# A change to a kernel

A Trainium2 kernel in raw Bass. Each change is traced through the code before it is run; then its result is given, and at the end why.

## The inputs

The reference program's inputs, by name, type and shape:

~~~text
x: float32 [2, 512, 128]
ctx_768: float32 [2, 154, 96]
L0_attn_w_attn: float32 [128, 384]
L0_attn_w_proj: float32 [128, 128]
L0_attn_lambda_q1: float32 [4]
L0_attn_lambda_q2: float32 [4]
L0_attn_lambda_k1: float32 [4]
L0_attn_lambda_k2: float32 [4]
L0_attn_gamma: float32 [8]
L0_xattn_Wq: float32 [128, 1024]
L0_xattn_Wk: float32 [96, 1024]
L0_xattn_Wv: float32 [96, 1024]
L0_xattn_Wo: float32 [1024, 128]
L0_xattn_bo: float32 [128]
L0_ffn_Wr: float32 [128, 8]
L0_ffn_br: float32 [8]
L0_ffn_Wi: float32 [8, 128, 512]
L0_ffn_bi: float32 [8, 512]
L0_ffn_Wg: float32 [8, 128, 512]
L0_ffn_bg: float32 [8, 512]
L0_ffn_Wo: float32 [8, 512, 128]
L0_ffn_bo: float32 [8, 128]
L0_ffn_gamma: float32 [8, 128]
L0_ffn_beta: float32 [8, 128]
~~~

## The kernel

This version passes the check below. Parts that the changes do not touch are left out, as marked.

~~~python
from contextlib import ExitStack
import numpy as np
import concourse.bass as bass
from concourse import mybir
F32 = mybir.dt.float32
F32R = mybir.dt.float32r
BF16 = mybir.dt.bfloat16
I32 = mybir.dt.int32
ALU = mybir.AluOpType
ACT = mybir.ActivationFunctionType
AX = mybir.AxisListType
P = 128
NB, TB, D = 2, 512, 128
T = NB * TB
QT, NT = TB // P, T // P
HD = 4
SH = D // HD
GH = 4
NG = SH // GH
STEPS = NB * NG
# ... lines 21 to 27 left out
XH, XD, KC, DE = 16, 64, 154, 96
XCOLS = XH * KC
XT = -(-XCOLS // P)
XPAD = XT * P
HPC = 3
XCH = -(-XH // HPC)
FOLD_RING = [6, 7, 5, 4]
# ... lines 35 to 44 stand in the diff
V_GROUPS = -(-XT // 3)
NE, F = 8, 512
FT = F // P
MAX_SLOTS = [(3, (0, 1)), (3, (2, 3)), (0, (0, 1, 2, 3)), (2, (0, 1)), (2, (2, 3)), (1, (0, 1, 2, 3))]
ROWS_SLOT = 2
SLOTS = len(MAX_SLOTS)
SLOT_AT = {0: 0, 1: 1, 3: 2, 4: 3, 6: 4, 8: 5}
PAIRS = 8
# ... lines 53 to 55 left out
SCORE_UNITS = []
for _h in (0, 2):
    SCORE_UNITS += [(0, (_h,)), (1, (_h,)), (0, (_h + 1,)), (1, (_h + 1,)), (2, (_h, _h + 1))]
UNITS = len(SCORE_UNITS)
DIAGONAL_DONE = [SCORE_UNITS.index((0, (_h,))) + 1 for _h in range(GH)]
# ... lines 61 to 70 stand in the diff
for _i in range(-2, STEPS - 2):
# ... lines 72 to 77 stand in the diff
for _k in range(XT):
    _banks = [h // HPO for h in segments(_k)]
    OUTPUT_RUNS.append([(_banks.index(c), _banks.count(c), c) for c in sorted(set(_banks))])
OUTPUT_LAST = [max(k for k in range(XT) if c in [h // HPO for h in segments(k)]) for c in range(XOB)]
def decoder_layer(nc, A, out):
    ctx = ExitStack()
    with ctx:
        def sb(name, shape, dt=F32):
            return ctx.enter_context(nc.sbuf_tensor(name, shape, dt))
        def sem(name):
            return ctx.enter_context(nc.semaphore(name))
# ... lines 89 to 97 left out
        ident = cut(columns, 0, P)
# ... lines 99 to 110 left out
        x_tok = sb("x_tok", [P, NT, D])
        scaled_proj = sb("scaled_proj", [P, D])
        lam = sb("lam", [P, 8])
        small = sb("small", [P, 6, NT * XH])
# ... lines 115 to 124 left out
        stacks = sb("stacks", [P, 4, 2, TB], BF16)
# ... lines 126 to 147 left out
        wqT = sb("wqT", [P, XH // 2, D])
        attn = wqT[:, :, :].rearrange("p a b -> p (a b)").rearrange("p (s i c) -> p s i c", s=STEPS, i=QT)
# ... lines 150 to 152 left out
        turned = [outputs[:, T + TB * b:T + TB * (b + 1)] for b in range(NB)]
        attn_rms = outputs[:, 0:T].rearrange("p (n c) -> p n c", n=NT)
# ... lines 155 to 160 left out
        x1 = sb("x1", [P, NT, D])
# ... lines 162 to 166 left out
        x1T = sb("x1T", [P, 2, T], F32R)
# ... lines 168 to 182 left out
        xneg_rows = sb("xneg_rows", [32, NB, TB], BF16)
        rec = small[:, 5, 0:2 * XH].rearrange("p (n h) -> p n h", n=2)
        duo = [ctx.enter_context(nc.psum_tensor(f"duo{n}", [P, 2, TB], F32)) for n in range(2)]
        bank = [duo[n // 2][:, n % 2, :] for n in range(4)]
        bank += [ctx.enter_context(nc.psum_tensor(f"bank{n}", [P, TB], F32))[:, :] for n in range(4, 8)]
        scratch = nc.dram_tensor("scratch", [NB * D * COMBOS, 2, TB], BF16, kind="Internal").ap()
        S = {n: sem(n) for n in (
# ... lines 190 to 192 left out
            "xproj_taken", "final_ready", "head_inv_done", "head_scaled", "head_done", "qk_ready", "v_ready",
            "v_copied", "high_ready", "parts_ready", "kt_ready", "kt_copied", "fold_ready", "fold_high",
            "fold_low", "max_ready", "slot_free", "neg_high", "neg_low", "rows_ready", "rows_copied",
            "st_ready", "exp_done", "masked", "v_staged", "pv_done", "ot_copied", "otr_done", "head_taken",
            "vb_ready", "vb_copied", "attn_ready", "attnT_ready", "attnT_copied", "proj_ready", "x1_ready",
            "x1T_ready", "x1T_high", "x1T_low", "dve_step", "lam_exp", "lam_in", "xmax_ready", "xmax_taken",
            "xneg_done", "xrows_ready", "xrows_copied", "xst_ready", "xexp_done", "xpv_ready", "xnorm_done",
            "xtr_ready", "xtr_copied", "xproj_ready", "x2_ready", "x2T_ready", "x2T_high", "x2T_low",
# ... lines 201 to 207 stand in the diff
        w_loaded = [sem(f"w_loaded{n}") for n in range(2)]
        block = ctx.enter_context(nc.Block())
        def has(n):
            return 0 <= n < STEPS
        BODIES = range(-2, STEPS + 2)
        def turned_pair(i):
            return (i - 3) // 2 if i >= 3 and i % 2 else None
        def turn_home(i):
# ... lines 216 to 221 stand in the diff
            sp.dma_start(xT[:, 0:TB], A["xT"][:, 0:TB]).then_inc(S["loaded_x"], 16)
            sp.dma_start(xT[:, TB:T], A["xT"][:, TB:T]).then_inc(S["loaded_x1"], 16)
            sp.dma_start(ctx_pad[0:DE, :, P:P + KC], A["ctxT"]).then_inc(S["loaded_cross"], 16)
            sp.dma_start(wk, A["wk"]).then_inc(S["loaded_cross"], 16)
            rows = scratch.rearrange("(b p c) o t -> b o p c t", b=NB, c=COMBOS)
            sp.wait_ge(S["consts_ready"], 2)
            def write(b, o, first, step, n, source, done):
                sp.dma_start(rows[b, o][:, first:first + step * (n - 1) + 1:step, :],
                             source.unsqueeze(1).broadcast_to([P, n, TB])).then_inc(done, 16)
            for b in range(NB):
                for o, source in enumerate((zeros_b, ones_b)):
                    write(b, o, SHIFT_ROW, 1, SHIFT_ROWS, source, S["written0"])
            sp.dma_start(wqT[:, :, :], A["wqT"].rearrange("(a p) d -> p a d", p=P)).then_inc(S["loaded_wq"], 16)
            def write_parts(b):
                sp.wait_ge(S["parts_ready"], 4 * (b + 1))
                for o, table in enumerate((Q_ROWS, K_ROWS)):
# ... lines 238 to 253 left out
            sp.wait_ge(S["written0"], writes + 16 * 2 * NB)
# ... lines 255 to 257 left out
            for i in BODIES:
# ... lines 259 to 264 left out
                if has(i + 3):
                    if i > 0:
                        sp.wait_ge(S["st_ready"], UNITS * i)
# ... lines 268 to 275 left out
            sp.wait_ge(S["st_ready"], UNITS * STEPS)
# ... lines 277 to 290 left out
            sp.wait_ge(S["v_staged"], STEPS)
# ... lines 292 to 294 left out
            sp.wait_ge(S["xpv_ready"], NT * XOB)
# ... lines 296 to 302 left out
        def _(act):
# ... lines 304 to 310 left out
            for b in range(NB):
                act.wait_ge(S["v_ready"], b + 1)
                nc.scalar.copy(v_all[:, b * NG:(b + 1) * NG, :, :].rearrange("p g j d -> p j g d"),
                               bank[4 + b].rearrange("p (j g d) -> p j g d", j=QT, g=NG)).then_inc(S["v_copied"], 1)
            act.dma_start(x_tok[:, :, :], A["x"].rearrange("(n p) d -> p n d", p=P)).then_inc(S["loaded_tok"], 16)
            act.dma_start(wo[:, :, :], A["wo"].rearrange("(k p) d -> p k d", p=P)).then_inc(S["loaded_tok"], 16)
            act.dma_start(gamma_beta[:, :], A["gamma_beta"]).then_inc(S["loaded_tok"], 16)
            for n in range(XH // 2):
# ... lines 319 to 321 left out
                for half in range(2):
                    own = slice(XD * half, XD * (half + 1))
                    nc.scalar.copy(kT[own, 2 * n + half, :], bank[FOLD_RING[n % 4]][own, 0:NB * KC]).then_inc(S["kt_copied"], 1)
            act.wait_ge(S["lam_in"], 1)
            nc.scalar.activation(lam[:, 2:4], lam[:, 0:2], ACT.Exp).then_inc(S["lam_exp"], 1)
            for n in range(NB * XCH):
                b, c = divmod(n, XCH)
                to, w = fold_heads(0, b, c)
                act.wait_ge(S["fold_ready"], n + 1)
                nc.scalar.activation(to, bank[FOLD_RING[n % 4]][:, 0:w * KC].rearrange("p (h s) -> p h s", h=w), ACT.Copy,
                                     scale=0.125).then_inc(S["fold_high"], 1)
            def copy_cross_v(n):
                b, g = divmod(n, V_GROUPS)
# ... lines 335 to 354 stand in the diff
                    act.wait_ge(S["otr_done"], pair - 1)
                nc.scalar.copy(out_t[pair % 2][:, :], bank[6]).then_inc(S["ot_copied"], 1)
            for i in BODIES:
                pair = turned_pair(i)
                if has(i):
                    if i >= 2:
                        act.wait_ge(S["pv_done"], i - 1)
                    if pair is not None:
                        take_out(pair)
                    for u, (part, heads) in enumerate(SCORE_UNITS):
                        act.wait_ge(S["st_ready"], UNITS * i + u + 1)
                        source = bank[EXP_RING[(UNITS * i + u) % 3]]
                        if part < 2:
                            to = pr[i % 2][:, heads[0], TB * part:TB * (part + 1)]
                        else:
                            to = pr[i % 2][:, heads[0]:heads[0] + 2, 2 * TB:HEAD_COLS]
                            source = source.rearrange("p (h t) -> p h t", h=2)
                        nc.scalar.activation(to, source, ACT.Exp).then_inc(S["exp_done"], 1)
                        beside(i, u)
# ... lines 374 to 390 stand in the diff
                    act.wait_ge(S["xpv_ready"], QT * XOB * b)
                for k in range(XT):
                    act.wait_ge(S["xst_ready"], XT * b + k + 1)
                    nc.scalar.activation(xprobs[:, k, :], bank[SCORE_RING[(XT * b + k) % 3]],
                                         ACT.Exp).then_inc(S["xexp_done"], 1)
                    if b == 0 and k == TURN_AT:
                        copy_turned(1)
                    if b == 0 and k == X1T_AT:
                        copy_x1T(1)
                    if b == 1 and k == X2T_AT:
                        copy_x2T(0)
                for t in range(QT):
                    n = QT * b + t
                    for half in range(2):
                        act.wait_ge(S["xtr_ready"], 2 * n + half + 1)
                        nc.scalar.copy(xattnT[:, n % 2, 4 * half:4 * half + 4, :],
# ... lines 407 to 409 left out
            act.wait_ge(S["xpv_ready"], NT * XOB)
# ... lines 411 to 428 left out
            for half in range(2):
                act.wait_ge(S["coefT_ready"], half + 1)
                nc.scalar.copy(coefT[half], bank[6 + half][0:2 * NE, :]).then_inc(S["coefT_copied"], 1)
            to = out.rearrange("(n p) d -> p n d", p=P)
            for half in range(2):
                own = slice(half * QT, (half + 1) * QT)
                act.wait_ge(S["final_ready"], half + 1)
                act.dma_start(to[:, own, :], weighted[:, own, :]).then_inc(S["stored"], 16)
        @block.gpsimd
        def _(pool):
# ... lines 439 to 442 left out
            for n, (region, value) in enumerate(pads):
                nc.gpsimd.memset(region, value).then_inc(S["pads_ready"], 1)
                pool.wait_ge(S["pads_ready"], n + 1)
            for n, (region, value) in enumerate(((ones_b, 1.0), (zeros_b, 0.0))):
# ... lines 447 to 450 left out
            pool.wait_ge(S["v_copied"], NB)
            for i in range(STEPS):
                if i >= 2:
                    pool.wait_ge(S["pv_done"], i - 1)
                at = 16 * (i % 2)
                nc.gpsimd.tensor_copy(v_now[:, i % 2, :, :, at:at + 8],
                                      v_all[:, i, :, :].rearrange("p j (h d) -> p j h d", h=2)).then_inc(S["v_staged"], 1)
                for h in range(GH):
                    pool.wait_ge(S["exp_done"], UNITS * i + DIAGONAL_DONE[h])
# ... lines 460 to 465 stand in the diff
                if e >= 2:
                    pool.wait_ge(S["up_ready"], 4 * FT * (e - 1))
                for m in range(2):
# ... lines 469 to 473 left out
            def residual(e, half):
                n = 2 * e + half
                if half == 0:
                    pool.wait_ge(S[f"rows_loaded{e % 2}"], 16 * (e // 2 + 1))
                    nc.gpsimd.tensor_tensor(rows_e[:, e % 2, 1, :], rows_e[:, e % 2, 1, :], rows_e[:, e % 2, 1, :],
                                            ALU.add).then_inc(S["rows2_ready"], 1)
                    pool.wait_ge(S["rows2_ready"], e + 1)
                if n >= 2:
                    pool.wait_ge(S["down_taken"], n - 1)
                nc.gpsimd.tensor_tensor(xres[:, half, :].rearrange("p (n d) -> p n d", n=QT),
                                        x2d[:, half * QT:(half + 1) * QT, :],
                                        rows_e[:, e % 2, 1:2, :].broadcast_to([P, QT, D]),
                                        ALU.add).then_inc(S["xres_ready"], 1)
            def accumulate(e):
                pool.wait_ge(S["weighted_ready"], e + 1)
                for half in range(2):
# ... lines 490 to 492 left out
                    nc.gpsimd.tensor_tensor(acc[:, own, :], x2[:, own, :] if e == 0 else acc[:, own, :],
                                            weighted[:, own, :], ALU.add).then_inc(S["acc_done"], 1)
            split(0)
            pool.wait_ge(S["xst_ready"], NB * XT)
            pool.wait_ge(S["xpv_ready"], NT * XOB)
# ... lines 498 to 510 left out
        def _(dve):
            count = [0]
            def link(ins):
                count[0] += 1
                ins.then_inc(S["dve_step"], 1)
                dve.wait_ge(S["dve_step"], count[0])
            def rsqrt(y, v, tmp):
                link(nc.vector.tensor_scalar(tmp.bitcast(I32), v.bitcast(I32), 1, None, ALU.logical_shift_right))
                link(nc.vector.tensor_scalar(y.bitcast(I32), tmp.bitcast(I32), -1.0, float(0x5F3759DF),
                                             ALU.mult, ALU.add))
                for _ in range(3):
                    link(nc.vector.tensor_tensor(tmp, y, y, ALU.mult))
                    link(nc.vector.scalar_tensor_tensor(out=tmp, in0=tmp, scalar=-0.5, in1=v, op0=ALU.mult, op1=ALU.mult))
                    link(nc.vector.scalar_tensor_tensor(out=y, in0=tmp, scalar=1.5, in1=y, op0=ALU.add, op1=ALU.mult))
            def statistics(src, tiles, mv, stats):
                for t in range(tiles):
                    ins = nc.vector.bn_stats(stats[:, t, :], src[:, t, :])
                    if t == tiles - 1:
                        link(ins)
                for t in range(tiles):
# ... lines 531 to 547 stand in the diff
                    own = slice(b * TB, (b + 1) * TB)
                    n = 2 * b + o
                    dve.wait_ge(S["high_ready"], n + 1)
                    link(nc.vector.scalar_tensor_tensor(out=rest[:, o, :], in0=bank[n], scalar=[0.25, 1.0][o],
                                                        in1=parts[:, o, 0, own], op0=ALU.mult, op1=ALU.subtract))
# ... lines 553 to 557 left out
            nc.vector.tensor_scalar(bgh[:, :, :], bg, 0.5, None, ALU.mult).then_inc(S["bgh_ready"], 1)
            lv = lambdas
            link(nc.vector.tensor_tensor(small[:, 0, 0:8].rearrange("p (a d) -> p a d", a=2), lv[:, :, 0, :],
                                         lv[:, :, 1, :], ALU.mult))
            nc.vector.tensor_reduce(lam[:, 0:2], small[:, 0, 0:8].rearrange("p (a d) -> p a d", a=2), AX.X,
                                    ALU.add).then_inc(S["lam_in"], 1)
            link(nc.vector.tensor_scalar(scaled_proj[:, :], w_proj, gamma_col, 1.0 - LAMBDA_INIT,
                                         ALU.mult, ALU.mult))
            dve.wait_ge(S["lam_exp"], 1)
            link(nc.vector.tensor_tensor(lam[:, 4:5], lam[:, 3:4], lam[:, 2:3], ALU.subtract))
            link(nc.vector.tensor_scalar(lam[:, 5:6], lam[:, 4:5], -LAMBDA_INIT, None, ALU.add))
# ... lines 569 to 579 left out
            def head_math(pair, home):
# ... lines 581 to 585 left out
                nc.vector.tensor_scalar(odd, odd, lam[:, 5:6], None, ALU.mult).then_inc(S["head_scaled"], 1)
                dve.wait_ge(S["head_scaled"], pair + 1)
                nc.vector.tensor_tensor(head_val[:, :, :], o[:, :, 0:8],
                                        head_inv[:, :].unsqueeze(2).broadcast_to([P, 2 * QT * GH, 8]),
                                        ALU.mult).then_inc(S["head_taken"], 1)
                val = head_val[:, :, :].rearrange("p (m two e) d -> p two e m d", two=2, e=2)
                dve.wait_ge(S["head_taken"], pair + 1)
                nc.vector.tensor_tensor(attn[:, 2 * pair:2 * pair + 2, :, :].rearrange("p s i (h d) -> p s (i h) d", h=2),
                                        val[:, 0], val[:, 1], ALU.add).then_inc(S["head_done"], 1)
# ... lines 595 to 599 left out
            def take_slot(i, n):
                s = i + 2
                home = duo[RING.index(("max", SLOTS * s + n)) % 2]
# ... lines 603 to 606 left out
                dve.wait_ge(S["max_ready"], SLOTS * s + n + 1)
# ... lines 608 to 613 left out
                nc.vector.tensor_reduce(neg_max[:, s % 2, heads[0]:heads[-1] + 1, qt], source, AX.X, ALU.max,
                                        negate=True).then_inc(S["slot_free"], 1)
            def body(i):
                pair = turned_pair(i)
                for u in range(UNITS):
                    if has(i + 2) and u in SLOT_AT:
                        take_slot(i, SLOT_AT[u])
                        if i == -2:
# ... lines 622 to 635 stand in the diff
                    s = i + 2
                    m = neg_max[:, s % 2, :, :]
                    dve.wait_ge(S["slot_free"], SLOTS * (s + 1))
                    nc.vector.tensor_copy(neg_maxb[:, s % 2, 0, :, :], m).then_inc(S["neg_high"], 1)
# ... lines 640 to 673 stand in the diff
                n, c = divmod(m, XCH)
                t = n % QT
                w = min(HPC, XH - HPC * c)
                ring = MAX_RING[n // QT]
                if m == QT * XCH:
                    dve.wait_ge(S["xrows_ready"], 1)
                dve.wait_ge(S["xmax_ready"], m + 1)
                nc.vector.tensor_reduce(xneg[:, t, HPC * c:HPC * c + w],
                                        bank[ring[m % QT_CHUNKS % len(ring)]][:, 0:w * KC].rearrange("p (h s) -> p h s", s=KC),
                                        AX.X, ALU.max, negate=True).then_inc(S["xmax_taken"], 1)
                if c == XCH - 1:
                    dve.wait_ge(S["xmax_taken"], m + 1)
                    link(nc.vector.tensor_copy(xnegb[:, t, 0, :], xneg[:, t, :]))
                    nc.vector.tensor_tensor(xnegb[:, t, 1, :], xneg[:, t, :], xnegb[:, t, 0, :],
# ... lines 688 to 697 stand in the diff
            link(ins)
            low_part(1)
            for b in range(NB):
                for t in range(QT):
# ... lines 702 to 704 left out
                    for k in range(XT):
                        if k in OUTPUT_LAST:
                            c = OUTPUT_LAST.index(k)
                            w = min(HPO, XH - HPO * c)
                            own = slice(HPO * c, HPO * c + w)
# ... lines 710 to 712 left out
                            nc.vector.tensor_tensor(xattn[:, n % 2, :].rearrange("p (h d) -> p h d", h=XH)[:, own, :],
                                                    o[:, :, 0:64],
                                                    rec[:, n % 2, own].unsqueeze(2).broadcast_to([P, w, 64]),
                                                    ALU.mult).then_inc(S["xnorm_done"], 1)
                        if b == 0 and k in VALUE_MAX:
                            take_maximum(QT_CHUNKS + XCH * t + VALUE_MAX.index(k))
                own = slice(b * QT, (b + 1) * QT)
                dve.wait_ge(S["xproj_ready"], QT * (b + 1))
                nc.vector.tensor_tensor(x2[:, own, :], bank[b].rearrange("p (n d) -> p n d", n=QT),
                                        x1[:, own, :], ALU.add).then_inc(S["xproj_taken"], 1)
                dve.wait_ge(S["xproj_taken"], b + 1)
                layer_norm(x2[:, own, :], x2[:, own, :], QT).then_inc(S["x2_ready"], 1)
# ... lines 725 to 755 left out
            stats = small[:, 0, 0:6 * NT].rearrange("p (n c) -> p n c", c=6)
            mv = small[:, 1, 0:2 * NT].rearrange("p (n c) -> p n c", c=2)
            v, y, tmp = small[:, 2, 0:NT], small[:, 3, 0:NT], small[:, 4, 0:NT]
            def gated(e, half, f):
# ... lines 760 to 763 left out
                nc.vector.scalar_tensor_tensor(out=hidden[half][:, f, :], in0=gate[:, f, :], scalar=1.0,
                                               in1=gelu[:, f, :], op0=ALU.add, op1=ALU.mult).then_inc(S["hidden_done"], 1)
            def take(e, half):
# ... lines 767 to 771 left out
                nc.vector.tensor_tensor(r[:, own, :], bank[4 + half].rearrange("p (n d) -> p n d", n=QT),
                                        xres[:, half, :].rearrange("p (n d) -> p n d", n=QT),
                                        ALU.add).then_inc(S["down_taken"], 1)
# ... lines 775 to 779 left out
            def apply(e, own, done):
                link(nc.vector.tensor_tensor(row[:, 0, own], y[:, own], coef[:, own, NE + e], ALU.mult))
                nc.vector.scalar_tensor_tensor(out=coef[:, own, e], in0=mv[:, own, 0], scalar=-1.0, in1=row[:, 0, own],
                                               op0=ALU.mult, op1=ALU.mult).then_inc(S["coef_ready"], 1)
# ... lines 784 to 795 left out
            dve.wait_ge(S["xtr_ready"], 2 * NT)
            nc.vector.tensor_scalar(x2d, x2, 2.0, None, ALU.mult).then_inc(S["applied"], 1)
# ... lines 798 to 825 left out
            for half, own in enumerate(halves):
# ... lines 827 to 829 left out
                layer_norm(weighted[:, own, :], weighted[:, own, :], QT).then_inc(S["final_ready"], 1)
        @block.tensor
        def _(pe):
# ... lines 833 to 846 left out
            for n in range(XH // 2):
                if n >= 4:
                    pe.wait_ge(S["kt_copied"], 2 * (n - 3))
                elif n == 2:
                    pe.wait_ge(S["v_copied"], NB)
                nc.tensor.matmul(bank[FOLD_RING[n % 4]][:, 0:NB * KC], wk[:, n * P:(n + 1) * P],
# ... lines 853 to 855 left out
            def fold_chunk(n):
# ... lines 857 to 859 left out
                for m, h in enumerate(range(XH)[FOLD_HEADS[c]]):
                    ins = nc.tensor.matmul(bank[FOLD_RING[n % 4]][:, m * KC:(m + 1) * KC],
                                           wqT[:, h // 2, :], kT[:, h, b * KC:(b + 1) * KC],
                                           start=True, stop=True)
                ins.then_inc(S["fold_ready"], 1)
            for n in range(NB * XCH - len(FOLD_AT)):
# ... lines 866 to 868 left out
            pe.wait_ge(S["parts_ready"], 8)
            pe.wait_ge(S["v_copied"], NB)
            pe.wait_ge(S["pads_ready"], 10)
# ... lines 872 to 878 stand in the diff
                qt, heads = MAX_SLOTS[n]
                home, w = duo[g % 2], (qt + 1) * P
                if n == 0:
                    pe.wait_ge(stack_loaded[b], 16 * (s // 4 + 1))
                    pe.wait_ge(alone_loaded[b], 16 * GH * (s // 4 + 1))
                two_before_taken(g)
                each = TB // w if qt < 2 else 1
                for m, h in enumerate(heads):
                    to, at = home[:, m // each, :], w * (m % each)
                    nc.tensor.matmul(to[:, at:at + w], stacks[:, b, 0, qt * P:(qt + 1) * P], k_alone[b][:, h, 0:w],
                                     start=(at == 0), stop=False, skip_group_check=True)
                for m in range(len(heads) // each):
                    to = home[:, m, 0:each * w].rearrange("p (h t) -> p h t", h=each)[:, :, qt * P:w]
                    ins = nc.tensor.matmul(to, identb[:, :], maskb[:, :].unsqueeze(1).broadcast_to([P, each, P]),
# ... lines 893 to 901 left out
            def score_unit(i, u):
# ... lines 903 to 905 left out
                if u == 0 and i == 0:
                    pe.wait_ge(S["fold_low"], NB * XCH)
                n = UNITS * i + u
                part, heads = SCORE_UNITS[u]
                if n >= 3:
                    pe.wait_ge(S["exp_done"], n - 2)
                to = bank[EXP_RING[n % 3]]
                for m, h in enumerate(heads):
                    for j, t, k, col in EXP_PARTS[part]:
                        at = col + m * TB // 2
# ... lines 916 to 919 left out
            def values(s, blocks):
                pe.wait_ge(S["masked"], GH * (s + 1))
                pe.wait_ge(S["exp_done"], UNITS * (s + 1))
                pe.wait_ge(S["v_staged"], s + 1)
                if s % 2 == 0 and s:
                    pe.wait_ge(S["ot_copied"], s // 2)
                for n in blocks:
                    j, t, k, col = VALUE_BLOCKS[n]
                    for h in range(GH):
                        ins = nc.tensor.matmul(bank[6][32 * h:32 * h + 32, t * P:(t + k) * P], v_now[:, s % 2, j, h // 2, :],
                                               pr[s % 2][:, h, col:col + k * P], start=(n == 0 and s % 2 == 0),
                                               stop=(n == len(VALUE_BLOCKS) - 1), skip_group_check=True)
                if n == len(VALUE_BLOCKS) - 1:
                    ins.then_inc(S["pv_done"], 1)
            def turn_pair(i, pair):
# ... lines 935 to 937 left out
                elif i < STEPS:
                    pe.wait_ge(S["rows_copied"], STEPS)
# ... lines 940 to 943 left out
            def body(i):
                pair = turned_pair(i)
                for u in range(UNITS):
                    if has(i + 2) and u in SLOT_AT:
                        max_slot(i, SLOT_AT[u])
                        if i == -2:
                            fold_chunk(FOLD_AT[SLOT_AT[u]])
                    if i == STEPS - 2 and SLOT_AT.get(u) == ROWS_SLOT:
                        pe.wait_ge(S["slot_free"], SLOTS * STEPS)
                        turn_rows(STEPS - 1, bank[3])
                    if has(i):
                        score_unit(i, u)
                    if pair is not None and u == TURN_TICK:
                        turn_pair(i, pair)
                    if has(i - 1) and u in VALUE_TICKS:
                        values(i - 1, VALUE_TICKS[u])
                    beside(i, u)
            def cross_value_group(n):
                b, g = divmod(n, V_GROUPS)
# ... lines 963 to 971 stand in the diff
                        at = max(P + k * P - KC * h, 0)
                        h = min(h, XH - 1)
                        ins = nc.tensor.matmul(to[:, 130 * m + 65 * s:130 * m + 65 * s + 65],
                                               ctx_pad[:, b, at:at + P],
                                               wv[:, h, :], start=True, stop=True)
                ins.then_inc(S["vb_ready"], 1)
            def turn_outputs(b):
# ... lines 979 to 997 stand in the diff
                w = min(HPC, XH - HPC * c) * KC
                ring = MAX_RING[n // QT]
                if m % QT_CHUNKS >= len(ring):
# ... lines 1001 to 1040 stand in the diff
                    pe.wait_ge(S["xrows_copied"], n // QT + 1)
                for half in range(2):
                    pe.wait_ge(S["xnorm_done"], XOB * (n + 1))
                    if n:
# ... lines 1045 to 1047 left out
                    for k in range(4):
                        ins = nc.tensor.transpose(bank[6 + half][:, k * P:(k + 1) * P],
                                                  xattn[:, n % 2, (4 * half + k) * P:(4 * half + k + 1) * P], ident)
                    ins.then_inc(S["xtr_ready"], 1)
            def cross_projection(n):
                pe.wait_ge(S["xtr_copied"], 2 * n + 2)
                to = bank[n // QT]
                for k in range(XH // 2):
                    ins = nc.tensor.matmul(to[:, (n % QT) * D:(n % QT + 1) * D], xattnT[:, n % 2, k, :], wo[:, k, :],
# ... lines 1057 to 1063 left out
            for b in range(NB):
                for k in range(XT):
                    m = XT * b + k
                    if k == 0:
                        pe.wait_ge(S["xrows_copied"], b + 1)
                        pe.wait_ge(S["x1T_low"], b + 1)
                        if b:
                            pe.wait_ge(S["xnorm_done"], QT * XOB * b)
                        else:
                            pe.wait_ge(S["exp_done"], UNITS * STEPS)
                    if m >= 3:
                        pe.wait_ge(S["xexp_done"], m - 2)
                    to = bank[SCORE_RING[m % 3]]
# ... lines 1077 to 1091 left out
                if b == 0:
                    pe.wait_ge(S["vb_copied"], NB * V_GROUPS)
                    pe.wait_ge(S["x1T_low"], NB)
                pe.wait_ge(S["xexp_done"], XT * (b + 1))
                for t in range(QT):
                    n = QT * b + t
                    started, done = [], OUTPUT_LAST
                    for k in range(XT):
                        for first, heads, c in OUTPUT_RUNS[k]:
                            if c not in started and n:
                                pe.wait_ge(S["xnorm_done"], XOB * (n - 1) + c + 1)
                            at = 65 * (segments(k)[first] % HPO)
# ... lines 1104 to 1120 left out
            def up(e, half):
# ... lines 1122 to 1124 left out
                for f in range(FT):
                    cols = slice(f * P, (f + 1) * P)
                    n = (2 * e + half) * FT + f
                    for m in range(2):
                        to = bank[2 * (f % 2) + m]
# ... lines 1130 to 1151 left out
            pe.wait_ge(S["xnorm_done"], NT * XOB)
            pe.wait_ge(S["x2T_low"], 1)
            for e in range(NE):
# ... lines 1155 to 1157 left out
                else:
                    turn_x2(1)
                    pe.wait_ge(S["x2T_copied"], NB)
                    pe.wait_ge(S["xnorm_done"], NT * XOB)
# ... lines 1162 to 1165 left out
                    pe.wait_ge(S["x2T_low"], NB)
# ... lines 1167 to 1218 left out
~~~

## The check

Each version is built for the chip and then run in the instruction-level simulator with its race detector on. The run must end, and the outputs must be finite and agree with the reference within bounds. A version can fail by a data race, a semaphore race, a deadlock, NaN or inf, wrong values, a read of memory that it has not written, or a refusal by the build. The simulator fills memory that was never written with NaN and refuses most reads of bytes that still belong to an earlier tile.

## Change 1, to the kernel above

~~~diff
--- before.py
+++ after.py
@@ -35,10 +35,11 @@
 FOLD_HEADS = [slice(HPC * c, min(HPC * (c + 1), XH)) for c in range(XCH)]
 HPO = 7
 XOB = -(-XH // HPO)
-MAX_RING, SCORE_RING = [[3, 4, 2], [1, 2]], [2, 3, 4]
-NORM_BANK = [2, 5]
+MAX_RING, SCORE_RING = [[1, 2], [1, 2]], [2, 3, 4]
+NORM_BANK = 5
+ROWS_BANK = [5, 7]
 VALUE_MAX = [3, 6, 9, 12, 15, 18]
-TURN_AT, PROJ_AT, X1T_AT = 4, 6, 15
+TURN_AT, PROJ_AT, X1T_AT = 9, 12, 19
 X2T_AT = 14
 XTR_AT, XPROJ_AT = 6, 13
 QT_CHUNKS = QT * XCH
@@ -61,10 +62,12 @@
 EXP_RING = [4, 5, 7]
 HEAD_COLS = 10 * P
 FOLD_AT = {n: NB * XCH - SLOTS + n for n in range(SLOTS)}
-V_AT = [{2: 0, 5: 1, 8: 2}, {5: 3, 7: 4, 9: 5}]
-MAX_TICK = 4
-MAX_EARLY = UNITS - MAX_TICK
-V_BESIDE_MAX = {MAX_EARLY + 1 + 2 * n: 6 + n for n in range(NB * V_GROUPS - 6)}
+ROOTS_BODY = 10
+NORM_AT = {(11, 7): 0, (12, 7): 1, (13, 9): 2}
+V_AT = {STEPS - 2: {3: 0, 5: 1, 7: 2, 9: 3}, STEPS - 1: {1: 4, 3: 5, 6: 6, 8: 7},
+        STEPS: {0: 8, 3: 9, 5: 10, 8: 11}, STEPS + 1: {1: 12, 2: 13}}
+CHUNK_TICKS = [(STEPS - 2, u) for u in range(3, UNITS)] + [(STEPS - 1, u) for u in range(UNITS)] + [(STEPS, u) for u in range(7)]
+CHUNK_AT = {at: m for m, at in enumerate(CHUNK_TICKS)}
 VALUE_BLOCKS = sorted((j, t, k, TB * part + col) for part, blocks in enumerate(EXP_PARTS) for j, t, k, col in blocks)
 TURN_SLOT = sum(1 for t in SLOT_AT if t < TURN_TICK)
 RING = []
@@ -72,6 +75,9 @@
     RING += [("max", SLOTS * (_i + 2) + n) for n in range(SLOTS)]
     if _i >= 3 and _i % 2:
         RING.insert(len(RING) - SLOTS + TURN_SLOT, ("turn", (_i - 3) // 2))
+    for (_b, _u), _n in NORM_AT.items():
+        if _b == _i:
+            RING.insert(len(RING) - sum(1 for t in SLOT_AT if t > _u), ("norm", _n))
 def segments(k):
     return [h for h in range(XH) if h * KC < (k + 1) * P and (h + 1) * KC > k * P]
 OUTPUT_RUNS = []
@@ -201,7 +207,7 @@
             "x2T_copied", "split_done", "up_ready", "gelu_done", "tanh_done", "hidden_done", "down_ready",
             "down_taken", "logits_ready", "gate_exp_in", "gate_exp", "xres_ready", "weighted_ready", "acc_done",
             "applied", "coef_ready", "coefT_ready", "coefT_copied", "corr_ready", "stored", "bgh_ready",
-            "rows2_ready")}
+            "rows2_ready", "squared", "roots_ready", "proj_added")}
         alone_loaded = [sem(f"alone_loaded{n}") for n in range(4)]
         stack_loaded = [sem(f"stack_loaded{n}") for n in range(4)]
         shift_loaded = [sem(f"shift_loaded{n}") for n in range(4)]
@@ -216,6 +222,16 @@
             if i < STEPS - 2:
                 return duo[RING.index(("turn", turned_pair(i))) % 2][:, 0, :]
             return bank[3] if i < STEPS else bank[7]
+        def attn_flat(b):
+            return wqT[:, :, :].rearrange("p a b -> p (a b)")[:, b * TB:(b + 1) * TB]
+        def scale_heads(engine, b, t):
+            roots = small[:, 3, 0:NG * QT * 2].rearrange("p (s i h) -> p s i h", s=NG, i=QT)
+            return engine.tensor_tensor(
+                attn_rms[:, b * QT + t, :].rearrange("p (g h d) -> p g h d", g=NG, h=2),
+                attn[:, b * NG:(b + 1) * NG, t, :].rearrange("p g (h d) -> p g h d", h=2),
+                roots[:, :, t, :].unsqueeze(3).broadcast_to([P, NG, 2, 8]), ALU.mult)
+        def norm_home(n, b):
+            return bank[NORM_BANK] if b else duo[RING.index(("norm", n)) % 2][:, 0, :]
         @block.sync
         def _(sp):
             sp.dma_start(w_attn, A["w_attn"]).then_inc(S["loaded_x"], 16)
@@ -335,20 +351,20 @@
                 w = min(3, XT - 3 * g)
                 act.wait_ge(S["vb_ready"], n + 1)
                 nc.scalar.copy(vblock[:, b, 3 * g:3 * g + w, :],
-                               bank[n % 2][:, 0:130 * w].rearrange("p (k c) -> p k c", k=w)).then_inc(S["vb_copied"], 1)
+                               bank[0][:, 0:130 * w].rearrange("p (k c) -> p k c", k=w)).then_inc(S["vb_copied"], 1)
             def copy_turned(b):
                 act.wait_ge(S["attnT_ready"], b + 1)
-                nc.scalar.copy(turned[b], bank[NORM_BANK[b]]).then_inc(S["attnT_copied"], 1)
+                nc.scalar.copy(turned[b], norm_home(0, b)).then_inc(S["attnT_copied"], 1)
             def copy_x1T(b):
                 act.wait_ge(S["x1T_ready"], b + 1)
-                nc.scalar.copy(x1T[:, 0, b * TB:(b + 1) * TB], bank[NORM_BANK[b]]).then_inc(S["x1T_high"], 1)
+                nc.scalar.copy(x1T[:, 0, b * TB:(b + 1) * TB], norm_home(2, b)).then_inc(S["x1T_high"], 1)
             def beside(i, u):
-                if i >= STEPS - 2:
-                    n = V_AT[i - STEPS + 2].get(u)
-                    if n is not None:
-                        copy_cross_v(n)
-                    if (i, u) == (STEPS - 1, 1):
-                        copy_turned(0)
+                if (i, u) == (11, 8):
+                    copy_turned(0)
+                if (i, u) == (14, 0):
+                    copy_x1T(0)
+                if i in V_AT and u in V_AT[i]:
+                    copy_cross_v(V_AT[i][u])
             def take_out(pair):
                 act.wait_ge(S["pv_done"], 2 * pair + 2)
                 if pair >= 2:
@@ -374,17 +390,15 @@
                 else:
                     if pair is not None:
                         take_out(pair)
-                    if i == STEPS:
-                        copy_x1T(0)
+                    for u in range(UNITS):
+                        beside(i, u)
             def copy_max_rows(b):
                 act.wait_ge(S["xrows_ready"], b + 1)
-                nc.scalar.copy(xneg_rows[:, b, :], bank[7][0:32, 0:TB // 2].bitcast(BF16)).then_inc(S["xrows_copied"], 1)
+                nc.scalar.copy(xneg_rows[:, b, :], bank[ROWS_BANK[b]][0:32, 0:TB // 2].bitcast(BF16)).then_inc(S["xrows_copied"], 1)
             def copy_x2T(b):
                 act.wait_ge(S["x2T_ready"], b + 1)
                 nc.scalar.copy(x2T[:, b * TB:(b + 1) * TB], bank[6 + b]).then_inc(S["x2T_copied"], 1)
                 nc.scalar.copy(x2Tr[:, 0, b * TB:(b + 1) * TB], bank[6 + b]).then_inc(S["x2T_high"], 1)
-            for n in V_BESIDE_MAX.values():
-                copy_cross_v(n)
             for b in range(NB):
                 copy_max_rows(b)
                 if b:
@@ -460,6 +474,14 @@
                     blocks = pr[i % 2][:, h, 0:TB].rearrange("p (j t) -> p j t", j=QT)
                     nc.gpsimd.affine_select(out=blocks, in_=blocks, compare_op=ALU.is_ge, fill=0.0, base=0,
                                             pattern=[[0, QT], [1, P]], channel_multiplier=-1).then_inc(S["masked"], 1)
+                if i == ROOTS_BODY - 1:
+                    pool.wait_ge(S["head_done"], NG // 2)
+                    nc.gpsimd.tensor_tensor(turned[0], attn_flat(0), attn_flat(0), ALU.mult).then_inc(S["squared"], 1)
+                if i == ROOTS_BODY:
+                    pool.wait_ge(S["roots_ready"], 1)
+                    for t in range(QT):
+                        ins = scale_heads(nc.gpsimd, 0, t)
+                    ins.then_inc(S["attn_ready"], 1)
             def split(e):
                 n = e % 2
                 pool.wait_ge(w_loaded[n], 16 * (e // 2 + 1))
@@ -531,17 +553,24 @@
                     ins = nc.vector.bn_aggr(mv[:, t, :], stats[:, t, :])
                     if t == tiles - 1:
                         link(ins)
-            def layer_norm(dst, src, tiles):
+            def norm_space(tiles):
+                mv = small[:, 1, 0:2 * tiles].rearrange("p (n c) -> p n c", c=2)
                 stats = small[:, 0, 0:6 * tiles].rearrange("p (n c) -> p n c", c=6)
-                mv = small[:, 1, 0:2 * tiles].rearrange("p (n c) -> p n c", c=2)
-                v, y, tmp = small[:, 2, 0:tiles], small[:, 3, 0:tiles], small[:, 4, 0:tiles]
-                statistics(src, tiles, mv, stats)
+                return (mv, stats) + tuple(small[:, n, 0:tiles] for n in (2, 3, 4))
+            def norm_roots(tiles):
+                mv, _, v, y, tmp = norm_space(tiles)
                 link(nc.vector.tensor_scalar(v, mv[:, :, 1], LN_EPS, None, ALU.add))
                 rsqrt(y, v, tmp)
+            def normalise(dst, src, tiles):
+                mv, _, _, y, _ = norm_space(tiles)
                 for t in range(tiles):
                     ins = nc.vector.tensor_scalar(dst[:, t, :], src[:, t, :], mv[:, t, 0:1], y[:, t:t + 1],
                                                   ALU.subtract, ALU.mult)
                 return ins
+            def layer_norm(dst, src, tiles):
+                statistics(src, tiles, *norm_space(tiles)[0:2])
+                norm_roots(tiles)
+                return normalise(dst, src, tiles)
             nc.vector.memset(kT, 0.0).then_inc(S["zeroed"], 1)
             for b in range(NB):
                 for o in range(2):
@@ -622,14 +651,20 @@
                             fold_low(FOLD_AT[SLOT_AT[u]])
                     if i == STEPS - 2 and SLOT_AT.get(u) == ROWS_SLOT:
                         copy_rows(STEPS - 1, bank[3])
-                    if (i, u) == (STEPS - 2, 3):
-                        head_rms(0)
-                    if (i, u) == (STEPS - 1, 3):
-                        first_norm(0)
-                    if (i, u) == (STEPS, 2):
+                    if (i, u) == (ROOTS_BODY, 5):
+                        head_roots(0)
+                    if (i, u) == (12, 9):
+                        first_add(0)
+                    if (i, u) == (13, 0):
+                        statistics(x1[:, 0:QT, :], QT, *norm_space(QT)[0:2])
+                    if (i, u) == (13, 3):
+                        norm_roots(QT)
+                    if (i, u) == (13, 6):
+                        normalise(x1[:, 0:QT, :], x1[:, 0:QT, :], QT).then_inc(S["x1_ready"], 1)
+                    if (i, u) == (14, 1):
                         low_part(0)
-                    if i == STEPS and u >= MAX_TICK:
-                        take_maximum(u - MAX_TICK)
+                    if (i, u) in CHUNK_AT:
+                        take_maximum(CHUNK_AT[i, u])
                     if pair is not None and u == TURN_TICK:
                         head_math(pair, turn_home(i))
                 if has(i + 2):
@@ -640,34 +675,34 @@
                     dve.wait_ge(S["neg_high"], s + 1)
                     nc.vector.tensor_tensor(neg_maxb[:, s % 2, 1, :, :], m, neg_maxb[:, s % 2, 0, :, :],
                                             ALU.subtract).then_inc(S["neg_low"], 1)
-            def head_rms(b):
-                dve.wait_ge(S["head_done"], NG // 2 * (b + 1))
+            def head_roots(b):
                 heads = NG * QT * 2
-                own = slice(b * NG, (b + 1) * NG)
                 ms, v, y, tmp = (small[:, n, 0:heads] for n in (1, 2, 3, 4))
-                flat = wqT[:, :, :].rearrange("p a b -> p (a b)")[:, b * TB:(b + 1) * TB]
-                link(nc.vector.tensor_tensor(turned[b], flat, flat, ALU.mult))
+                if b:
+                    dve.wait_ge(S["head_done"], NG // 2 * (b + 1))
+                    link(nc.vector.tensor_tensor(turned[b], attn_flat(b), attn_flat(b), ALU.mult))
+                else:
+                    dve.wait_ge(S["squared"], 1)
                 link(nc.vector.tensor_reduce(ms, turned[b].rearrange("p (n d) -> p n d", d=8), AX.X, ALU.add))
                 link(nc.vector.tensor_scalar(v, ms, 0.125, RMS_EPS, ALU.mult, ALU.add))
                 rsqrt(y, v, tmp)
-                roots = y.rearrange("p (s i h) -> p s i h", s=NG, i=QT)
-                for t in range(QT):
-                    ins = nc.vector.tensor_tensor(
-                        attn_rms[:, b * QT + t, :].rearrange("p (g h d) -> p g h d", g=NG, h=2),
-                        attn[:, own, t, :].rearrange("p g (h d) -> p g h d", h=2),
-                        roots[:, :, t, :].unsqueeze(3).broadcast_to([P, NG, 2, 8]), ALU.mult)
-                ins.then_inc(S["attn_ready"], 1)
-            def first_norm(b):
+                if b:
+                    for t in range(QT):
+                        ins = scale_heads(nc.vector, b, t)
+                    ins.then_inc(S["attn_ready"], 1)
+                else:
+                    nc.vector.tensor_copy(lam[:, 6:7], lam[:, 5:6]).then_inc(S["roots_ready"], 1)
+            def first_add(b):
                 own = slice(b * QT, (b + 1) * QT)
                 if b == 0:
                     dve.wait_ge(S["loaded_tok"], 48)
                 dve.wait_ge(S["proj_ready"], b + 1)
-                link(nc.vector.tensor_tensor(x1[:, own, :], bank[NORM_BANK[b]].rearrange("p (n d) -> p n d", n=QT),
-                                             x_tok[:, own, :], ALU.add))
-                layer_norm(x1[:, own, :], x1[:, own, :], QT).then_inc(S["x1_ready"], 1)
+                nc.vector.tensor_tensor(x1[:, own, :], norm_home(1, b).rearrange("p (n d) -> p n d", n=QT),
+                                        x_tok[:, own, :], ALU.add).then_inc(S["proj_added"], 1)
+                dve.wait_ge(S["proj_added"], b + 1)
             def low_part(b):
                 dve.wait_ge(S["x1T_high"], b + 1)
-                nc.vector.tensor_tensor(x1T[:, 1, b * TB:(b + 1) * TB], bank[NORM_BANK[b]],
+                nc.vector.tensor_tensor(x1T[:, 1, b * TB:(b + 1) * TB], norm_home(2, b),
                                         x1T[:, 0, b * TB:(b + 1) * TB].bitcast(F32),
                                         ALU.subtract).then_inc(S["x1T_low"], 1)
             def take_maximum(m):
@@ -688,10 +723,9 @@
                                             ALU.subtract).then_inc(S["xneg_done"], 1)
             for i in BODIES:
                 body(i)
-            for m in range(MAX_EARLY, QT_CHUNKS):
-                take_maximum(m)
-            head_rms(1)
-            first_norm(1)
+            head_roots(1)
+            first_add(1)
+            layer_norm(x1[:, QT:NT, :], x1[:, QT:NT, :], QT).then_inc(S["x1_ready"], 1)
             dve.wait_ge(S["x1T_ready"], NB)
             for t in range(NT):
                 ins = nc.vector.tensor_tensor(x1[:, t, :], x1[:, t, :], bo_bc, ALU.add)
@@ -872,7 +906,10 @@
             def two_before_taken(g):
                 if g >= 2:
                     kind, n = RING[g - 2]
-                    pe.wait_ge(S["slot_free"] if kind == "max" else S["head_taken"], n + 1)
+                    if kind == "norm":
+                        pe.wait_ge([S["attnT_copied"], S["proj_added"], S["x1T_low"]][n], 1)
+                    else:
+                        pe.wait_ge(S["slot_free"] if kind == "max" else S["head_taken"], n + 1)
             def max_slot(i, n):
                 s = i + 2
                 g, b = RING.index(("max", SLOTS * s + n)), s % 4
@@ -963,9 +1000,10 @@
                 if n == 0:
                     pe.wait_ge(S["loaded_wv"], 16)
                     pe.wait_ge(S["slot_free"], SLOTS * STEPS)
-                if n >= 2:
-                    pe.wait_ge(S["vb_copied"], n - 1)
-                to = bank[n % 2]
+                    pe.wait_ge(S["x1T_low"], 1)
+                else:
+                    pe.wait_ge(S["vb_copied"], n)
+                to = bank[0]
                 for m, k in enumerate(range(3 * g, min(3 * g + 3, XT))):
                     for s in range(2):
                         h = segments(k)[0] + s
@@ -979,19 +1017,25 @@
                 pe.wait_ge(S["attn_ready"], b + 1)
                 if b:
                     pe.wait_ge(S["exp_done"], UNITS * STEPS)
+                else:
+                    two_before_taken(RING.index(("norm", 0)))
                 for t in range(QT):
-                    ins = nc.tensor.transpose(bank[NORM_BANK[b]][:, t * P:(t + 1) * P], attn_rms[:, b * QT + t, :], ident)
+                    ins = nc.tensor.transpose(norm_home(0, b)[:, t * P:(t + 1) * P], attn_rms[:, b * QT + t, :], ident)
                 ins.then_inc(S["attnT_ready"], 1)
             def project(b):
                 pe.wait_ge(S["attnT_copied"], b + 1)
+                if b == 0:
+                    two_before_taken(RING.index(("norm", 1)))
                 for t in range(QT):
-                    ins = nc.tensor.matmul(bank[NORM_BANK[b]][:, t * D:(t + 1) * D], turned[b][:, t * P:(t + 1) * P],
+                    ins = nc.tensor.matmul(norm_home(1, b)[:, t * D:(t + 1) * D], turned[b][:, t * P:(t + 1) * P],
                                            scaled_proj[:, :], start=True, stop=True)
                 ins.then_inc(S["proj_ready"], 1)
             def turn_x1(b):
                 pe.wait_ge(S["x1_ready"], b + 1)
+                if b == 0:
+                    two_before_taken(RING.index(("norm", 2)))
                 for t in range(QT):
-                    ins = nc.tensor.transpose(bank[NORM_BANK[b]][:, t * P:(t + 1) * P], x1[:, b * QT + t, :], ident)
+                    ins = nc.tensor.transpose(norm_home(2, b)[:, t * P:(t + 1) * P], x1[:, b * QT + t, :], ident)
                 ins.then_inc(S["x1T_ready"], 1)
             def max_chunk(m):
                 n, c = divmod(m, XCH)
@@ -1001,40 +1045,33 @@
                     pe.wait_ge(S["xmax_taken"], m - len(ring) + 1)
                 elif m == QT_CHUNKS:
                     pe.wait_ge(S["xmax_taken"], m)
-                elif m == 0:
-                    pe.wait_ge(S["exp_done"], UNITS * STEPS)
+                else:
+                    pe.wait_ge(S["slot_free"], SLOTS * STEPS)
                     pe.wait_ge(S["x1T_low"], 1)
                 nc.tensor.matmul(bank[ring[m % QT_CHUNKS % len(ring)]][:, 0:w], x1T[:, 0, n * P:(n + 1) * P],
                                  fold[:, 0, n // QT, HPC * KC * c:HPC * KC * c + w],
                                  start=True, stop=True).then_inc(S["xmax_ready"], 1)
-            def beside(i, u):
-                if i == STEPS - 1 and u == 1:
-                    turn_outputs(0)
-                if i == STEPS - 1 and u == 3:
-                    project(0)
-                if i in (STEPS - 2, STEPS - 1) and u in V_AT[i - STEPS + 2]:
-                    cross_value_group(V_AT[i - STEPS + 2][u])
-                if i == STEPS and u == 1:
-                    turn_x1(0)
-                if i == STEPS and u >= MAX_TICK:
-                    max_chunk(u - MAX_TICK)
-            for i in BODIES:
-                body(i)
             def max_rows_of(b):
                 pe.wait_ge(S["xneg_done"], QT * (b + 1))
                 if b == 0:
-                    pe.wait_ge(S["head_taken"], PAIRS)
+                    pe.wait_ge(S["exp_done"], UNITS * STEPS)
                 else:
                     pe.wait_ge(S["xtr_copied"], 2 * QT)
                 for t in range(QT):
-                    ins = nc.tensor.transpose(bank[7][0:32, t * P // 2:(t + 1) * P // 2].bitcast(BF16),
+                    ins = nc.tensor.transpose(bank[ROWS_BANK[b]][0:32, t * P // 2:(t + 1) * P // 2].bitcast(BF16),
                                               xnegb[:, t, :, :].rearrange("p a h -> p (a h)"), identb[:, :])
                 ins.then_inc(S["xrows_ready"], 1)
-            for m in range(MAX_EARLY, QT_CHUNKS):
-                max_chunk(m)
-                if m in V_BESIDE_MAX:
-                    cross_value_group(V_BESIDE_MAX[m])
-            max_rows_of(0)
+            def beside(i, u):
+                if (i, u) in NORM_AT:
+                    (turn_outputs, project, turn_x1)[NORM_AT[i, u]](0)
+                if i in V_AT and u in V_AT[i]:
+                    cross_value_group(V_AT[i][u])
+                if (i, u) in CHUNK_AT:
+                    max_chunk(CHUNK_AT[i, u])
+                if (i, u) == (STEPS + 1, 0):
+                    max_rows_of(0)
+            for i in BODIES:
+                body(i)
             pe.wait_ge(S["ind_loaded"], 16)
             def cross_transposes(n):
                 if n % QT == 0:
~~~

### Trace

1. The hunks, in order.
 - Constants: `MAX_RING[0]` becomes [1, 2]; `NORM_BANK` is 5, `ROWS_BANK` is [5, 7]; TURN/PROJ/X1T_AT are 9, 12, 19.
 - New `ROOTS_BODY`, `NORM_AT`, `V_AT` and `CHUNK_AT`; three "norm" entries enter RING.
 - Three semaphores; helpers `attn_flat`, `scale_heads`, `norm_home`.
 - ACT: V copies read bank 0 only; `copy_turned(0)` at (11,8), `copy_x1T(0)` at (14,0); row copies from `ROWS_BANK`.
 - Pool: squares into `turned[0]` at i=9 and scales heads at i=10.
 - DVE: `layer_norm` is split; `head_roots`, `first_add`, statistics and chunk maxima move to earlier ticks.
 - PE: `two_before_taken` learns "norm"; V groups use bank 0; norm work moves to earlier bodies, and the remaining chunks and `max_rows_of(0)` move into the bodies.

2. Counts. STEPS=16, UNITS=10, XCH=6, QT_CHUNKS=24, V_GROUPS=7. `CHUNK_TICKS` holds 7+10+7 = 24 ticks. `V_AT` holds 4+4+4+2 = 14 groups, numbered 0 to 13. `beside` visits every one, since BODIES runs -2 to 17 and ACT's else branch now loops over u.

3. RING order against PE order. Bodies -2 to 10 give 78 slots and 4 turns, so body 11 starts at 82. It has 6 slots, one turn and norm 0. One slot tick (8) exceeds 7, so norm 0 is index 88 and the last slot 89. PE runs `beside(11,7)` after slot tick 6 and before tick 8, which agrees. Body 12 puts norm 1 at 95, its last slot at 96. Body 13 is 97 to 103, then norm 2 at 104. TURN_TICK is not printed; any value up to 7 keeps norm 0's place, and 9 would not in body 11.

4. Are norm homes released before reuse? Norm 0 (88) is duo[0], bank 0. Index 90, slot 0 of body 12, waits `attnT_copied` >= 1, which ACT's only reader of that bank raises. Norm 1 (95) is bank 2; index 97 waits `proj_added` >= 1, raised by DVE's read. Norm 2 (104) is bank 0 and has no RING successor; V group 0 takes bank 0 after `pe.wait_ge(S["x1T_low"], 1)`. `low_part` itself waits `x1T_high`, so both readers are finished. Each norm writer calls `two_before_taken` first.

5. Can the new chain deadlock? Pool at i=9 masks, then waits `head_done` >= 4: pairs 0 to 3, the last in body 9, which fills steps 0 to 7, exactly `attn_flat(0)`. DVE at (10,5) waits `squared`. Pool at i=10 masks first, then waits `roots_ready`. PE at (11,7) waits `attn_ready`. ACT at (11,8) waits `attnT_ready`, after PE has issued unit (11,8)'s predecessors and the transposes. PE (12,7) projects, DVE (12,9) adds, DVE (13,6) raises `x1_ready`, PE (13,9) transposes, ACT (14,0) copies, DVE (14,1) subtracts, PE (14,3) continues. Each wait points to an earlier tick, or to an earlier operation in the same tick.

6. Does `roots_ready` cover the roots? `rsqrt` links each operation with a DVE wait, and the following `lam[:, 6:7]` copy carries the increment. Printed code uses only lam columns 0 to 5. Pool reads `small[:, 3]`; the next printed writer is `norm_roots` at (13,3). DVE has by then waited `proj_ready`, which follows `attn_ready`, so the read is finished. Only the last of Pool's four scale operations increments. The Trainium skill says GpSimd queues are FIFO and each Q7 core works through its own share, with completion needing all cores, so the last implies the first three.

7. Pool operands: all in SBUF, three free dimensions [8, 2, 8], no PSUM, as the chip requires. The four scales touch disjoint tiles, so the skill's warning about cross-core reads between consecutive Pool instructions does not bite.

8. `attn_ready` now has two incrementing engines. Can DVE's increment meet PE's first wait? DVE's is in `head_roots(1)`, after DVE waited `proj_ready`, hence after PE passed `attn_ready` >= 1. They are ordered.

9. Statistics at (13,0), roots at (13,3), normalise at (13,6): does anything between overwrite small rows 1 to 3? `take_slot` writes `neg_max`; printed `head_math` lines use `head_inv` and `head_val`. Lines 581-585 are left out, so this rests on the visible part. `norm_space` returns five items and each unpacking takes five, or the first two.

10. Chunks. m=0 waits `slot_free` >= 96 and `x1T_low`; bank 1's last tenant is slot 102, bank 2's is slot 103. m=2 waits `xmax_taken` >= 1; m=23 waits 22. m=24 waits 24, and m=25 through the else branch is covered by that. DVE at (14,3) does `copy_rows` before its maximum; PE does `turn_rows` before its chunk. At the turn tick of body 15, DVE takes a chunk before `head_math`, but PE waits on no `head_taken` there.

11. V groups: group n waits `vb_copied` >= n, one bank. Group 8 at (16,0) needs ACT's copy at (15,8); group 12 at (17,1) needs (16,8). ACT's `take_out(7)` before group 12's copy needs `pv_done` 16, from body 16. Closed.

12. Removed waits. `max_rows_of(0)` lost `head_taken` >= 8 but left bank 7 for bank 5, guarded by `exp_done` 160. Then cross scores write bank 3 at m=1: has pair 6 been read? DVE's `head_math(6)` in body 15 precedes the maxima of body 16, and PE waited `xneg_done` >= 4. Bank 2 at m=0 follows the same chain. Pair 7's bank 7 is next printed as written by cross transposes after `xnorm_done`, later on DVE.

13. Bank 5 in the tail: rows, then `turn_outputs(1)` at k=9. PE waited `xrows_copied` >= 1 at k=0. `project(1)` waits `attnT_copied` 2; `turn_x1(1)` waits `x1_ready` 2, after `first_add(1)`. k=19 exists because XT=20. ACT's copies sit after the matching exponentials. No cycle.

14. Earlier writes into buffers: `turned[0]` from body 9 and `attn_rms` from body 10 are views of `outputs`, whose definition is left out; so are those of `xneg` and `xnegb`, written from body 14. No printed line puts another user there.

15. Weighing: no printed line leaves a wait unmet or an access unordered. The riskiest new access is V group 0's write of bank 0 over norm 2, closed by `pe.wait_ge(S["x1T_low"], 1)`. The remaining doubt is aliasing of `outputs` in unseen lines. The forecast is a pass.

Verdict before the run: it passes the check (chance of passing: 77 in 100).

### Result

The version passed the check. It also gave the right result on a Trainium2 chip.

## Why change 1 passed

A near version failed with a data race:

~~~text
RaceCondition: Single-core race (core 0)
READ(stacks) without proper synchronization with prior op WRITE(stacks) that updates ind_loaded to 16, but this READ only waited on ind_loaded >= 0. The prior op is SDMA packets on HWDGE queue of SP (qSPDynamicHW) engines 0,1,2,3,4,5,6,7,8,9,10,11,12,13,14,15 (#139 on engine 0).
Prior Instruction I-226 :  SP DMACopy wait:S[st_ready]>=160 out=[dt.bfloat16@stacks_set:[[4096, 32], [1, 2560]]] in=[dt.bfloat16@in_indicator_set:[[2560, 32], [1, 2560]]] queue=qSPDynamicHW mode=Copy oob_is_err=True cce_op=AluOpType.bypass single_packet=False ant_dge_precooked=True  update:S[ind_loaded]+=16
[cut]
~~~

From that version to this one:

~~~diff
--- before.py
+++ after.py
@@ -1073,6 +1073,4 @@
             for i in BODIES:
                 body(i)
-            for i in BODIES:
-                body(i)
             pe.wait_ge(S["ind_loaded"], 16)
             def cross_transposes(n):
~~~

The easiest place to break is the PE tail. The change deletes `for i in BODIES: body(i)` from before `max_rows_of` and puts it back after the new `beside`, because chunks, V groups and `max_rows_of(0)` now run inside the bodies. It must stand exactly once, just before `pe.wait_ge(S["ind_loaded"], 16)`.

The near version has it twice. The first run brings `st_ready` to 160 (UNITS 10 × STEPS 16). That releases the SP copy in the message, `wait:S[st_ready]>=160`, which overwrites 32 partitions × 2560 elements of `stacks` with the indicator. The second run reads `stacks` again. The message does not name the reader; it is likely the `max_slot` matmul with `stacks[:, b, 0, ...]`, whose `stack_loaded` wait the first run had already met. It had waited on `ind_loaded >= 0`, and the only printed `ind_loaded` wait stands after the loops.

The rule comes from the message: a read must be ordered after the write it follows, here through `ind_loaded`. With one run, the tail's wait covers later readers.

The moved norm work holds too. Norms 0, 1 and 2 sit at RING 88, 95 and 104, on banks 0, 2 and 0, and `two_before_taken` or `x1T_low` releases each before reuse.

The trace in hindsight. The forecast was right. Steps 4, 5 and 12 decided it: the RING indices 88, 95, 104, the head chain from body 9 to (14,1), and the switch of row transposes to bank 5 all recount. The trace never noted that the moved `BODIES` loop must remain single, the point the near version breaks. Steps 3, 9, 10 and 14 leaned on left-out lines: TURN_TICK, the start of `head_math`, part of `turn_pair`, and the definition of `outputs`. The pass settles those doubts for this check. The chip's right result is a separate observation on the hardware.

To carry over. When a change moves an engine's main loop past new helper definitions, count that the loop stands once, and check which buffers a DMA released by the loop's final semaphore count then overwrites.
